# A change to a kernel

A Trainium2 kernel in Tile for eight cores. Each change is traced through the code before it is run; then its result is given, and at the end why.

## The inputs

From the reference program:

~~~python
kernel_name = 'mk_seq_preln_d1_jaxref_r4_40e712'
~~~

The reference program's inputs, by name, type and shape, before any split over the cores:

~~~text
L0_attn_x: bfloat16 [8, 512, 256]
L0_attn_ln1_w: bfloat16 [256]
L0_attn_ln1_b: bfloat16 [256]
L0_attn_q_w: bfloat16 [64, 256]
L0_attn_q_b: bfloat16 [64]
L0_attn_k_w: bfloat16 [64, 256]
L0_attn_k_b: bfloat16 [64]
L0_attn_v_w: bfloat16 [256, 256]
L0_attn_v_b: bfloat16 [256]
L0_attn_o_w: bfloat16 [256, 256]
L0_attn_o_b: bfloat16 [256]
L0_attn_ln2_w: bfloat16 [256]
L0_attn_ln2_b: bfloat16 [256]
L0_attn_f1_w: bfloat16 [1024, 256]
L0_attn_f1_b: bfloat16 [1024]
L0_attn_f2_w: bfloat16 [256, 1024]
L0_attn_f2_b: bfloat16 [256]
L0_ffn_W_fc: bfloat16 [1024, 256]
L0_ffn_ln_w: bfloat16 [1024]
L0_ffn_ln_b: bfloat16 [1024]
L0_ffn_W_proj: bfloat16 [256, 1024]
~~~

## The kernel

This version passes the check below.

~~~python
from contextlib import ExitStack
import concourse.bass as bass
import concourse.tile as tile
from concourse import mybir
from concourse.libnrt import get_dma_mask_from_physical, logical_to_physical_core_id
FP = mybir.dt.float32
BF = mybir.dt.bfloat16
ACT = mybir.ActivationFunctionType
ALU = mybir.AluOpType
AX = mybir.AxisListType
PSUM = bass.MemoryType.PSUM
GROUP = [list(range(8))]
EPS = 1e-5
CORES = ("core_a", "core_b", "hbm")
def input_shard_spec():
    return {
        "L0_attn_x": (CORES, None, None),
        "L0_attn_f1_w": (CORES, None),
        "L0_attn_f1_b": (CORES,),
        "L0_attn_f2_w": (None, CORES),
        "L0_ffn_W_fc": (CORES, None),
        "L0_ffn_W_proj": (None, CORES),
        "L0_ffn_ln_w": (CORES,),
        "L0_ffn_ln_b": (CORES,),
    }
def kernel(tc, ins, outs):
    nc = tc.nc
    with (
        tc.tile_pool(name="const", bufs=1) as cp,
        tc.tile_pool(name="work", bufs=2) as wp,
        tc.tile_pool(name="ptr", bufs=2, space=PSUM) as ptr,
        tc.tile_pool(name="pmm", bufs=4, space=PSUM) as pmm,
        tc.tile_pool(name="psm", bufs=2, space=PSUM) as psm,
    ):
        body(tc, nc, ins, outs, cp, wp, ptr, pmm, psm)
class InOrder:
    def __init__(self, tc, eng):
        self.tc, self.eng, self.last = tc, eng, None
    def pin(self, ins):
        if self.last is not None:
            self.tc.add_manual_dep(
                ins.ins, self.last.ins.name,
                mybir.DependencyInfo(mybir.DependencyClass.NoSync, mybir.DependencyReason.DATA),
                reason="keep_in_program_order",
            )
        self.last = ins
        return ins
    def __getattr__(self, name):
        f = getattr(self.eng, name)
        def call(*a, **k):
            return self.pin(f(*a, **k))
        return call
def body(tc, nc, ins, outs, cp, wp, ptr, pmm, psm):
    out = outs[0]
    x = ins["L0_attn_x"]
    g = lambda n: ins["L0_attn_" + n]
    V, S, G, T, Y = (InOrder(tc, e) for e in (nc.vector, nc.scalar, nc.gpsimd, nc.tensor, nc.sync))
    plan = []
    st8 = {}
    def at(t, fn, *a):
        plan.append((t, len(plan), fn, a))
    ident = cp.tile([128, 128], BF, name="ident")
    G.memset(ident[:], 1.0)
    G.affine_select(out=ident[:], in_=ident[:], compare_op=ALU.is_equal, fill=0.0, base=0,
                    pattern=[[1, 128]], channel_multiplier=-1)
    nhalf = cp.tile([128, 4], FP, name="nhalf")
    V.memset(nhalf[:], -0.5)
    ones = cp.tile([128, 128], BF, name="ones")
    V.memset(ones[:], 1.0)
    onesf = cp.tile([128, 128], FP, name="onesf")
    V.memset(onesf[:], 1.0)
    vt = cp.tile([128, 4, 257], BF, name="vt")
    V.memset(vt[:, :, 256:257], 1.0)
    xs = cp.tile([128, 4, 256], BF, name="xs")
    xsrc = x[0, :, :].rearrange("(c p) d -> p c d", p=128)
    ow = cp.tile([128, 2, 256], BF, name="ow")
    vw = cp.tile([128, 2, 256], BF, name="vw")
    qk = cp.tile([128, 256], BF, name="qk")
    f1n = cp.tile([128, 256], BF, name="f1n")
    f2n = cp.tile([128, 2, 128], BF, name="f2n")
    fpn = cp.tile([128, 2, 256], BF, name="fpn")
    obr = cp.tile([128, 256], BF, name="obr")
    f2br = cp.tile([128, 256], BF, name="f2br")
    va = cp.tile([128, 5], BF, name="va")
    vo = cp.tile([128, 2], BF, name="vo")
    vb = cp.tile([128, 7], BF, name="vb")
    def col(t, i, v, n, eng):
        eng.dma_start(t[:, i:i + n], v[:].rearrange("(k p) -> p k", k=n))
    with nc.allow_non_contiguous_dma(reason="vector columns"):
        Y.dma_start(xs[:, 0, :], xsrc[:, 0, :])
        Y.dma_start(qk[0:64, :], g("q_w")[:, :])
        Y.dma_start(qk[64:128, :], g("k_w")[:, :])
        Y.dma_start(ow[:], g("o_w")[:, :].rearrange("(k p) d -> p k d", p=128))
        Y.dma_start(vw[:], g("v_w")[:, :].rearrange("(k p) d -> p k d", p=128))
        Y.dma_start(xs[:, 1, :], xsrc[:, 1, :])
        col(vo, 0, g("v_b"), 2, Y)
        Y.dma_start(xs[:, 2, :], xsrc[:, 2, :])
        Y.dma_start(xs[:, 3, :], xsrc[:, 3, :])
        Y.dma_start(f1n[:], g("f1_w")[:, :])
        Y.dma_start(f2n[:], g("f2_w")[:, :].rearrange("(k p) h -> p k h", p=128))
        Y.dma_start(obr[:], g("o_b")[:].unsqueeze(0).to_broadcast([128, 256]))
        col(vb, 0, g("ln2_w"), 2, Y)
        col(vb, 2, g("ln2_b"), 2, Y)
        col(vb, 4, g("f1_b"), 1, Y)
        col(vb, 5, ins["L0_ffn_ln_w"], 1, Y)
        col(vb, 6, ins["L0_ffn_ln_b"], 1, Y)
        Y.dma_start(fpn[:, 0, :], ins["L0_ffn_W_fc"][:, :])
        Y.dma_start(fpn[:, 1, :].rearrange("p (k h) -> p k h", k=2),
                    ins["L0_ffn_W_proj"][:, :].rearrange("(k p) h -> p k h", p=128))
        Y.dma_start(f2br[:], g("f2_b")[:].unsqueeze(0).to_broadcast([128, 256]))
        col(va, 0, g("ln1_w"), 2, G)
        col(va, 2, g("ln1_b"), 2, G)
        G.dma_start(va[0:64, 4:5], g("q_b")[:].unsqueeze(1))
        G.dma_start(va[64:128, 4:5], g("k_b")[:].unsqueeze(1))
    mask = cp.tile([128, 128], BF, name="mask")
    identf = cp.tile([128, 128], FP, name="identf")
    def mk_mask():
        G.affine_select(out=mask[:], in_=ones[:], compare_op=ALU.is_ge, fill=0.0, base=0,
                        pattern=[[1, 128]], channel_multiplier=-1)
    gs = cp.tile([128, 2], FP, name="gs")
    gr = cp.tile([128, 8, 2], FP, name="gr")
    m1f = cp.tile([128, 257], FP, name="m1f")
    w12f = cp.tile([128, 8, 257], FP, name="w12f")
    m2f = cp.tile([128, 260], FP, name="m2f")
    w34f = cp.tile([128, 8, 260], FP, name="w34f")
    m1, w12, m2, w34 = (t[:].bitcast(BF) for t in (m1f, w12f, m2f, w34f))
    o = [cp.tile([128, 256], BF, name=f"o{c}") for c in range(4)]
    every = [cp.tile([128, 8, 256], BF, name=f"every{c}") for c in range(4)]
    vaf = cp.tile([128, 6], FP, name="vaf")
    vbf = cp.tile([128, 7], FP, name="vbf")
    qkT = cp.tile([128, 2, 128], BF, name="qkT")
    woT = cp.tile([128, 2, 256], BF, name="woT")
    wvo = cp.tile([128, 2, 256], BF, name="wvo")
    vbo = cp.tile([1, 256], BF, name="vbo")
    def four(shape, dt, nm, n=4):
        return [cp.tile(shape, dt, name=f"{nm}{c}") for c in range(n)]
    xn = four([128, 256], BF, "xn")
    y0 = four([128, 256], BF, "y0")
    xf = four([128, 256], BF, "xf")
    y1 = four([128, 256], FP, "y1")
    res = four([128, 256], FP, "res")
    hn = four([128, 256], BF, "hn")
    x1 = four([128, 256], FP, "x1")
    x1l = four([128, 256], FP, "x1l")
    zn = four([128, 256], BF, "zn")
    xnT = four([128, 2, 128], BF, "xnT")
    hnT = four([128, 2, 256], BF, "hnT", 2)
    znT = four([128, 2, 256], BF, "znT", 2)
    phq = four([64, 128], BF, "phq")
    phk = four([64, 128], BF, "phk")
    g1 = four([128, 8, 256], BF, "g1", 2)
    g2 = four([128, 8, 256], BF, "g2", 2)
    g2s = four([128, 8, 256], BF, "g2s", 2)
    mv0 = four([128, 2], FP, "mv0")
    mv1 = four([128, 2], FP, "mv1")
    mv2 = four([128, 2], FP, "mv2")
    tt = four([128, 4], FP, "tt")
    rs = four([128, 5], FP, "rs")
    csr = cp.tile([128, 256], FP, name="csr")
    lbr = cp.tile([128, 256], FP, name="lbr")
    with ExitStack() as stack:
        def enter():
            st8["cc"] = stack.enter_context(tc.collective(
                replica_groups=GROUP, sems=7,
                shared_outs=[gr[:], w12f[:], w34f[:]] + [e[:] for e in every]))
            for one in st8["cc"].barrier_signals:
                if one.engine == mybir.EngineType.Pool:
                    tc.add_manual_dep(one, G.last.ins.name,
                                      mybir.DependencyInfo(mybir.DependencyClass.NoSync, mybir.DependencyReason.DATA),
                                      reason="keep_in_program_order")
        def bcast(i, dst, src):
            cc = st8["cc"]
            inc = cc.remote_dma_broadcast_einops(dst, src, remote_sem=cc.sems[i], repeat="R p f -> S p R f")
            G.pin(cc.last_trigger)
            cc.wait_inc(cc.sems[i], inc, acquire=[dst])
        def power(c, i):
            G.tensor_tensor(rs[c][:, i:i + 1], tt[c][:, i:i + 1], nhalf[:, 0:1], ALU.pow)
        def bn(src, nm, c):
            st = st8["bn", nm, c] = wp.tile([128, 6], FP, name="bn" + nm, bufs=4)
            V.bn_stats(st[:], src)
        def ag(mv, nm, c, i, m_=1.0, a_=EPS):
            V.bn_aggr(mv[:], st8["bn", nm, c][:])
            V.tensor_scalar(tt[c][:, i:i + 1], mv[:, 1:2], m_, a_, ALU.mult, ALU.add)
        def va_cast():
            V.tensor_copy(vaf[:, 0:5], va[:])
            V.tensor_scalar(vaf[:, 5:6], va[:, 4:5], 1.0, None, ALU.add)
        def vb_cast():
            V.tensor_copy(vbf[:], vb[:])
        def tr2(src):
            p = ptr.tile([128, 2, 128], BF, name="p", tag="tr")
            for k in range(2):
                T.transpose(p[:, k, :], src(k), ident[:])
            return p
        def wo_t(k):
            st8["wo", k] = tr2(lambda m: ow[:, m, k * 128:(k + 1) * 128])
        def wo_e(k):
            S.copy(woT[:, k, :].rearrange("p (m f) -> p m f", m=2), st8["wo", k][:])
        def qk_t():
            st8["qk"] = tr2(lambda k: qk[:, k * 128:(k + 1) * 128])
        def qk_e():
            S.copy(qkT[:], st8["qk"][:])
        def wvo_m():
            for d in range(2):
                p = st8["wvo", d] = pmm.tile([128, 256], FP, name="pw", tag="mm")
                for k in range(2):
                    T.matmul(p[:], vw[:, k, d * 128:(d + 1) * 128], woT[:, k, :], start=k == 0, stop=k == 1)
        def wvo_e():
            S.copy(wvo[:, 0, :], st8["wvo", 0][:])
            V.tensor_copy(wvo[:, 1, :], st8["wvo", 1][:])
        def vbo_m():
            pb = st8["vbo"] = psm.tile([1, 256], FP, name="pb", tag="sm")
            for k in range(2):
                T.matmul(pb[:], vo[:, k:k + 1], woT[:, k, :], start=k == 0, stop=k == 1)
        def vbo_e():
            S.copy(vbo[:], st8["vbo"][:])
        def bn0(c):
            bn(xs[:, c, :], "a", c)
        def ag0(c):
            ag(mv0[c], "a", c, 0, 1.0 + EPS, EPS * EPS)
        def ag0b(c):
            V.tensor_scalar(tt[c][:, 1:2], mv0[c][:, 1:2], EPS, None, ALU.add)
        def xn_(c):
            V.tensor_scalar(xn[c][:], xs[:, c, :], mv0[c][:, 0:1], rs[c][:, 0:1], ALU.subtract, ALU.mult)
        def nm_(c):
            V.tensor_scalar(rs[c][:, 4:5], mv0[c][:, 0:1], rs[c][:, 1:2], -1.0, ALU.mult, ALU.mult)
        def y0_(c):
            S.activation(y0[c][:], xs[:, c, :], ACT.Identity, bias=rs[c][:, 4:5], scale=rs[c][:, 1:2])
        def y0_add(c):
            G.tensor_tensor(y0[c][:], y0[c][:], obr[:], ALU.add)
        def xf_add(c):
            G.tensor_tensor(xf[c][:], xs[:, c, :], f2br[:], ALU.add)
        def xn_t(c):
            st8["xn", c] = tr2(lambda k: xn[c][:, k * 128:(k + 1) * 128])
        def xn_e(c):
            p = st8["xn", c]
            V.tensor_scalar(xnT[c][:, 0, :], p[:, 0, :], vaf[:, 0:1], vaf[:, 2:3], ALU.mult, ALU.add)
            S.activation(xnT[c][:, 1, :], p[:, 1, :], ACT.Identity, bias=vaf[:, 3:4], scale=vaf[:, 1:2])
        def qk_m(c):
            pq = st8["pq", c] = pmm.tile([128, 128], FP, name="pq", tag="mm")
            for k in range(2):
                T.matmul(pq[:], qkT[:, k, :], xnT[c][:, k, :], start=k == 0, stop=k == 1)
        def exp_(c):
            pq = st8["pq", c]
            e = st8["e", c] = wp.tile([128, 128], BF, name="e", bufs=4)
            S.activation(e[:], pq[:], ACT.Exp, bias=vaf[:, 4:5])
            z = st8["z", c] = wp.tile([128, 128], BF, name="z", bufs=4)
            S.activation(z[:], pq[:], ACT.Identity, bias=vaf[:, 5:6])
        def phi_(c):
            e, z = st8["e", c], st8["z", c]
            V.scalar_tensor_tensor(phq[c][:], e[0:64, :], 1.0, z[0:64, :], ALU.min, ALU.max)
            V.scalar_tensor_tensor(phk[c][:], e[64:128, :], 1.0, z[64:128, :], ALU.min, ALU.max)
        def v_m(c):
            p = st8["pv", c] = pmm.tile([128, 256], FP, name="pv", tag="mm")
            for k in range(2):
                T.matmul(p[:], xnT[c][:, k, :], wvo[:, k, :], start=k == 0, stop=False)
            T.matmul(p[:], ones[0:1, 0:128], vbo[:], start=False, stop=True)
        def v_e(c):
            S.copy(vt[:, c, 0:256], st8["pv", c][:])
        def sc_m(c):
            ps = st8["ps", c] = pmm.tile([128, 4, 128], FP, name="ps", tag="mm")
            for j in range(c, -1, -1):
                T.matmul(ps[:, j, :], phk[j][:], phq[c][:], start=True, stop=True)
        def sc_e(c):
            ps = st8["ps", c]
            sc = st8["sc", c] = wp.tile([128, 4, 128], BF, name="sc", bufs=4)
            V.tensor_tensor(sc[:, c, :], ps[:, c, :], mask[:], ALU.mult)
            if c:
                S.copy(sc[:, 0:c, :], ps[:, 0:c, :])
        def av_m(c):
            sc = st8["sc", c]
            pa = st8["pa", c] = pmm.tile([128, 257], FP, name="pa", tag="mm")
            for j in range(c + 1):
                T.matmul(pa[:], sc[:, j, :], vt[:, j, :], start=j == 0, stop=j == c)
        def den_(c):
            pa = st8["pa", c]
            d = st8["den", c] = wp.tile([128, 2], FP, name="den", bufs=4)
            V.tensor_scalar(d[:, 0:1], pa[:, 256:257], 1e-6, None, ALU.add)
            V.reciprocal(d[:, 1:2], d[:, 0:1])
        def y1_(c):
            V.scalar_tensor_tensor(y1[c][:], st8["pa", c][:, 0:256], st8["den", c][:, 1:2], y0[c][:], ALU.mult, ALU.add)
        def bn1(c):
            bn(y1[c][:], "b", c)
        def ag1(c):
            ag(mv1[c], "b", c, 2)
        def res_(c):
            G.tensor_tensor(res[c][:], xf[c][:], y1[c][:], ALU.add)
        def hn_(c):
            V.tensor_scalar(hn[c][:], y1[c][:], mv1[c][:, 0:1], rs[c][:, 2:3], ALU.subtract, ALU.mult)
        def hn_t(c):
            st8["hn", c] = tr2(lambda k: hn[c][:, k * 128:(k + 1) * 128])
        def hn_e(c):
            S.copy(hnT[c // 2][:, :, (c % 2) * 128:(c % 2 + 1) * 128], st8["hn", c][:])
        def f1_t():
            st8["f1"] = tr2(lambda k: f1n[:, k * 128:(k + 1) * 128])
        def f1_e():
            u = st8["f1u"] = wp.tile([128, 2, 128], BF, name="f1u")
            S.copy(u[:], st8["f1"][:])
        def f1_s():
            for k in range(2):
                V.tensor_scalar(m1[:, k * 128:(k + 1) * 128], st8["f1u"][:, k, :], vbf[:, k:k + 1], None, ALU.mult)
        def f1_b():
            pb = psm.tile([128, 1], FP, name="pb", tag="sm")
            for k in range(2):
                T.matmul(pb[:], st8["f1u"][:, k, :], vb[:, 2 + k:3 + k], start=k == 0, stop=k == 1)
            V.tensor_tensor(m1f[:, 256:257], pb[:], vbf[:, 4:5], ALU.add)
        def f2_t():
            st8["f2"] = tr2(lambda m: f2n[:, m, :])
        def f2_e():
            S.copy(m1[:, 256:512].rearrange("p (m f) -> p m f", m=2), st8["f2"][:])
        def gamma_sum():
            for i in range(2):
                j = wp.tile([128, 256], BF, name="junk")
                S.activation(j[:], fpn[:, i, :], ACT.Abs, accum_out=gs[:, i:i + 1])
        def q_g():
            gt = st8["gt"] = wp.tile([128, 2], FP, name="gt")
            V.tensor_reduce(gt[:], gr[:].rearrange("p r a -> p a r"), axis=AX.X, op=ALU.add)
            pg = st8["pg"] = psm.tile([128, 2], FP, name="pg", tag="sm")
            T.matmul(pg[:], onesf[:], gt[:], start=True, stop=True)
        def q_q():
            pg = st8["pg"]
            th = wp.tile([128, 2, 2], FP, name="th")
            n = 0.5 / (1024 * 256)
            V.tensor_scalar(th[:, 0, :], pg[:], n, 0.5e-6, ALU.mult, ALU.add)
            V.tensor_scalar(th[:, 1, :], pg[:], -n, -0.5e-6, ALU.mult, ALU.add)
            a = wp.tile([128, 2, 256], BF, name="a")
            q = st8["q"] = wp.tile([128, 2, 256], BF, name="q")
            for i in range(2):
                V.tensor_scalar(a[:, i, :], fpn[:, i, :], th[:, 1, i:i + 1], None, ALU.is_lt)
                V.scalar_tensor_tensor(q[:, i, :], fpn[:, i, :], th[:, 0, i:i + 1], a[:, i, :], ALU.is_gt, ALU.subtract)
        def q_t():
            q = st8["q"]
            st8["q0"] = tr2(lambda k: q[:, 0, k * 128:(k + 1) * 128])
            st8["q1"] = tr2(lambda k: q[:, 1, k * 128:(k + 1) * 128])
        def q_e():
            S.copy(m2[:, 0:256].rearrange("p (m f) -> p m f", m=2), st8["q0"][:])
            pu = st8["pu"] = wp.tile([128, 2, 128], BF, name="pu")
            V.tensor_copy(pu[:], st8["q1"][:])
            V.tensor_scalar(m2[:, 256:512].rearrange("p (m f) -> p m f", m=2), pu[:], vbf[:, 5:6], None, ALU.mult)
        def q_c():
            pc = psm.tile([128, 2, 2], FP, name="pc", tag="sm")
            for m in range(2):
                T.matmul(pc[:, m, :], st8["pu"][:, m, :], vb[:, 5:7], start=True, stop=True)
            V.tensor_copy(m2f[:, 256:260], pc[:].rearrange("p a b -> p (a b)"))
        def rows_m():
            V.tensor_copy(identf[:], ident[:])
            ct = wp.tile([128, 4], FP, name="ct")
            V.tensor_reduce(ct[:], w34f[:, :, 256:260].rearrange("p r a -> p a r"), axis=AX.X, op=ALU.add)
            pr = st8["pr"] = psm.tile([128, 2, 2, 128], FP, name="pr", tag="sm")
            for t in range(2):
                for m in range(2):
                    T.matmul(pr[:, t, m, :], ct[:, 2 * m + t:2 * m + t + 1].to_broadcast([128, 128]), identf[:],
                             start=True, stop=True)
        def rows_e():
            S.copy(csr[:], st8["pr"][:, 0, :, :].rearrange("p a b -> p (a b)"))
            S.copy(lbr[:], st8["pr"][:, 1, :, :].rearrange("p a b -> p (a b)"))
        def f1_up(h, b):
            p = pmm.tile([128, 256], FP, name="pf", tag="mm")
            for k in range(2):
                T.matmul(p[:], w12[:, b, k * 128:(k + 1) * 128], hnT[h][:, k, :], start=k == 0, stop=k == 1)
            S.activation(g1[h][:, b, :], p[:], ACT.Gelu, bias=w12f[:, b, 256:257])
        def f1_down(c):
            h, cs = c // 2, slice((c % 2) * 128, (c % 2 + 1) * 128)
            p = st8["pd", c] = pmm.tile([128, 256], FP, name="pf2", tag="mm")
            for b in range(8):
                T.matmul(p[:], g1[h][:, b, cs], w12[:, b, 256:512], start=b == 0, stop=b == 7)
        def x1_(c):
            V.tensor_tensor(x1[c][:], st8["pd", c][:], res[c][:], ALU.add)
        def bn2(c):
            bn(x1[c][:], "c", c)
        def ag2(c):
            ag(mv2[c], "c", c, 3)
        def zn_(c):
            V.tensor_scalar(zn[c][:], x1[c][:], mv2[c][:, 0:1], rs[c][:, 3:4], ALU.subtract, ALU.mult)
        def zn_t(c):
            st8["zn", c] = tr2(lambda k: zn[c][:, k * 128:(k + 1) * 128])
        def zn_e(c):
            V.tensor_copy(znT[c // 2][:, :, (c % 2) * 128:(c % 2 + 1) * 128], st8["zn", c][:])
        def lb_add(c):
            G.tensor_tensor(x1l[c][:], x1[c][:], lbr[:], ALU.add)
        def f2_up(h, b):
            p = pmm.tile([128, 2, 256], FP, name="pg2", tag="mm")
            for bb in range(2):
                for k in range(2):
                    T.matmul(p[:, bb, :], w34[:, b + bb, k * 128:(k + 1) * 128], znT[h][:, k, :], start=k == 0, stop=k == 1)
            S.activation(g2[h][:, b:b + 2, :], p[:], ACT.Gelu)
        def sq(h, b):
            V.tensor_tensor(g2s[h][:, b:b + 2, :], g2[h][:, b:b + 2, :], g2[h][:, b:b + 2, :], ALU.mult)
        def f2_down(c):
            h, cs = c // 2, slice((c % 2) * 128, (c % 2 + 1) * 128)
            psq = st8["psq", c] = psm.tile([128, 2], FP, name="psq", tag="sm")
            for b in range(8):
                T.matmul(psq[:, 0:1], g2[h][:, b, cs], ones[:, 0:1], start=b == 0, stop=b == 7)
            for b in range(8):
                T.matmul(psq[:, 1:2], g2s[h][:, b, cs], ones[:, 0:1], start=b == 0, stop=b == 7)
            p = st8["pp", c] = pmm.tile([128, 256], FP, name="pp", tag="mm")
            for b in range(8):
                T.matmul(p[:], g2[h][:, b, cs], w34[:, b, 256:512], start=b == 0, stop=b == 7)
        def var_(c):
            psq = st8["psq", c]
            q2 = st8["q2", c] = wp.tile([128, 4], FP, name="q2", bufs=4)
            V.tensor_scalar(q2[:, 3:4], psq[:, 0:1], -1.0 / 1024, None, ALU.mult)
            V.tensor_tensor(q2[:, 0:1], q2[:, 3:4], q2[:, 3:4], ALU.mult)
            V.scalar_tensor_tensor(q2[:, 1:2], psq[:, 1:2], 1.0 / 1024, q2[:, 0:1], ALU.mult, ALU.subtract)
            V.tensor_scalar(q2[:, 2:3], q2[:, 1:2], 0.0, EPS, ALU.max, ALU.add)
        def vp_(c):
            q2 = st8["q2", c]
            rr = st8["rr", c] = wp.tile([128, 2], FP, name="rr", bufs=4)
            if c < 2:
                G.tensor_tensor(rr[:, 0:1], q2[:, 2:3], nhalf[:, 0:1], ALU.pow)
            else:
                S.activation(rr[:, 1:2], q2[:, 2:3], ACT.Ln)
                S.activation(rr[:, 0:1], rr[:, 1:2], ACT.Exp, scale=-0.5)
        def o_(c):
            t = wp.tile([128, 256], FP, name="t")
            V.scalar_tensor_tensor(t[:], csr[:], st8["q2", c][:, 3:4], st8["pp", c][:], ALU.mult, ALU.add)
            V.scalar_tensor_tensor(o[c][:], t[:], st8["rr", c][:, 0:1], x1l[c][:], ALU.mult, ALU.add)
        def ln_load():
            S.preload_act_table_set("natural_log_exp_and_others")
        def gelu_load():
            S.preload_act_table_set("gelu_and_others")
        def tail():
            cc = st8["cc"]
            for arm in tc.SwitchCoreId([mybir.EngineType.Pool, mybir.EngineType.SP], n=128):
                rank = arm.logical % 8
                if rank:
                    to = logical_to_physical_core_id(arm.logical - rank)
                    mask_ = get_dma_mask_from_physical(int(arm), to)
                    for c in range(4):
                        cc.remote_dma(every[c][:, rank, :], o[c][:], remote_sem=cc.sems[3 + c], pid=to % 8,
                                      routing_id=arm.pa.rid, dma_engine_mask=mask_)
                else:
                    inc = 0
                    for r in range(1, 8):
                        frm = logical_to_physical_core_id(arm.logical + r)
                        inc += get_dma_mask_from_physical(frm, int(arm)).bit_count()
                    for c in range(4):
                        rows_ = slice(c * 128, (c + 1) * 128)
                        cc.wait_inc(cc.sems[3 + c], inc, acquire=[every[c][:]])
                        nc.sync.dma_start(out[0, rows_, :], o[c][:])
                        nc.sync.dma_start(out[1:8, rows_, :].rearrange("r p d -> p r d"), every[c][:, 1:8, :])
        at(3.6, wo_t, 0)
        at(3.65, wo_t, 1)
        at(3.9, wo_e, 0)
        at(3.9, wo_e, 1)
        at(3.95, wvo_m)
        at(3.0, va_cast)
        at(3.3, qk_t)
        at(3.6, qk_e)
        at(4.0, vbo_m)
        at(4.25, wvo_e)
        at(4.3, vbo_e)
        at(2.9, mk_mask)
        LAG = 1.2
        for c in range(4):
            u = LAG * c
            at(2.2 + u, bn0, c)
            at(2.5 + u, ag0, c)
            at(2.8 + u, ag0b, c)
            at(2.8 + u, power, c, 0)
            at(3.4 + u, power, c, 1)
            at(3.4 + u, xn_, c)
            at(3.8 + u, xn_t, c)
            at(4.2 + u, xn_e, c)
            at(4.6 + u, qk_m, c)
            at(4.8 + u, v_m, c)
            at(4.95 + u, exp_, c)
            at(5.3 + u, v_e, c)
            at(5.35 + u, phi_, c)
            at(5.38 + u, nm_, c)
            at(5.4 + u, y0_, c)
            at(5.7 + u, y0_add, c)
            at(5.75 + u, sc_m, c)
            at(6.0 + u, sc_e, c)
            at(6.4 + u, av_m, c)
            at(6.8 + u, den_, c)
            at(7.0 + u, y1_, c)
            at(7.4 + u, bn1, c)
            at(7.7 + u, ag1, c)
            at(7.5 + u, xf_add, c)
            at(8.0 + u, power, c, 2)
            at(8.1 + u, res_, c)
            at(8.6 + u, hn_, c)
            at(9.0 + u, hn_t, c)
            at(9.3 + u, hn_e, c)
        at(5.6, f1_t)
        at(5.65, f2_t)
        at(5.9, f1_e)
        at(6.1, f2_e)
        at(6.2, vb_cast)
        at(6.3, f1_s)
        at(6.4, f1_b)
        at(6.7, bcast, 1, w12f[:], m1f[:])
        at(6.9, gamma_sum)
        at(7.8, bcast, 0, gr[:], gs[:])
        at(12.0, q_g)
        at(12.4, q_q)
        at(13.6, q_t)
        at(13.9, q_e)
        at(14.3, q_c)
        at(14.8, bcast, 2, w34f[:], m2f[:])
        for b in range(8):
            at(11.0 + 0.35 * b, f1_up, 0, b)
            at(14.0 + 0.35 * b, f1_up, 1, b)
        for c in range(4):
            u = (c % 2) * 1.1 + (c // 2) * 2.6
            at(16.8 + u, f1_down, c)
            at(17.9 + u, x1_, c)
            at(18.2 + u, bn2, c)
            at(18.5 + u, ag2, c)
            at(18.7 + u, power, c, 3)
            at(19.3 + u, zn_, c)
            at(19.8 + u, zn_t, c)
            at(20.1 + u, zn_e, c)
        at(19.85, rows_m)
        at(20.2, rows_e)
        for c in range(4):
            at(21.0 + c, lb_add, c)
        for h in range(2):
            for b in range(0, 8, 2):
                at(21.5 + 0.3 * b + 2.6 * h, f2_up, h, b)
                at(22.0 + 0.3 * b + 2.6 * h, sq, h, b)
        for c in range(4):
            u = 1.5 * c
            at(27.0 + u, f2_down, c)
            at(28.0 + u, var_, c)
            at(28.1 + u, vp_, c)
            at(28.2 + u, o_, c)
        at(30.5, ln_load)
        at(10.0, gelu_load)
        at(99.0, tail)
        at(4.0, enter)
        for _, _, fn, a in sorted(plan, key=lambda e: e[:2]):
            fn(*a)
~~~

## The check

Each version is built for the chip and then run in the instruction-level simulator with its race detector on. The run must end, and the outputs must be finite and agree with the reference within bounds. A version can fail by a data race, a semaphore race, a deadlock, NaN or inf, wrong values, a read of memory that it has not written, or a refusal by the build. The simulator fills memory that was never written with NaN and refuses most reads of bytes that still belong to an earlier tile. Tile gives a tile its slot at its first write; tiles of one tag take their slots in the order in which the code first writes them, while other ready work may be reordered; a deadlock over slots is found when the kernel is built.

## Change 1, to the kernel above

~~~diff
--- before.py
+++ after.py
@@ -299,10 +299,11 @@
             for k in range(2):
                 V.tensor_scalar(m1[:, k * 128:(k + 1) * 128], st8["f1u"][:, k, :], vbf[:, k:k + 1], None, ALU.mult)
         def f1_b():
-            pb = psm.tile([128, 1], FP, name="pb", tag="sm")
+            pb = st8["f1b"] = psm.tile([128, 1], FP, name="pb", tag="sm")
             for k in range(2):
                 T.matmul(pb[:], st8["f1u"][:, k, :], vb[:, 2 + k:3 + k], start=k == 0, stop=k == 1)
-            V.tensor_tensor(m1f[:, 256:257], pb[:], vbf[:, 4:5], ALU.add)
+        def f1_bv():
+            V.tensor_tensor(m1f[:, 256:257], st8["f1b"][:], vbf[:, 4:5], ALU.add)
         def f2_t():
             st8["f2"] = tr2(lambda m: f2n[:, m, :])
         def f2_e():
@@ -314,6 +315,8 @@
         def q_g():
             gt = st8["gt"] = wp.tile([128, 2], FP, name="gt")
             V.tensor_reduce(gt[:], gr[:].rearrange("p r a -> p a r"), axis=AX.X, op=ALU.add)
+        def q_gm():
+            gt = st8["gt"]
             pg = st8["pg"] = psm.tile([128, 2], FP, name="pg", tag="sm")
             T.matmul(pg[:], onesf[:], gt[:], start=True, stop=True)
         def q_q():
@@ -337,14 +340,18 @@
             V.tensor_copy(pu[:], st8["q1"][:])
             V.tensor_scalar(m2[:, 256:512].rearrange("p (m f) -> p m f", m=2), pu[:], vbf[:, 5:6], None, ALU.mult)
         def q_c():
-            pc = psm.tile([128, 2, 2], FP, name="pc", tag="sm")
+            pc = st8["pc"] = psm.tile([128, 2, 2], FP, name="pc", tag="sm")
             for m in range(2):
                 T.matmul(pc[:, m, :], st8["pu"][:, m, :], vb[:, 5:7], start=True, stop=True)
-            V.tensor_copy(m2f[:, 256:260], pc[:].rearrange("p a b -> p (a b)"))
+        def q_cv():
+            V.tensor_copy(m2f[:, 256:260], st8["pc"][:].rearrange("p a b -> p (a b)"))
+        def identf_():
+            V.tensor_copy(identf[:], ident[:])
+        def rows_v():
+            ct = st8["ct"] = wp.tile([128, 4], FP, name="ct")
+            V.tensor_reduce(ct[:], w34f[:, :, 256:260].rearrange("p r a -> p a r"), axis=AX.X, op=ALU.add)
         def rows_m():
-            V.tensor_copy(identf[:], ident[:])
-            ct = wp.tile([128, 4], FP, name="ct")
-            V.tensor_reduce(ct[:], w34f[:, :, 256:260].rearrange("p r a -> p a r"), axis=AX.X, op=ALU.add)
+            ct = st8["ct"]
             pr = st8["pr"] = psm.tile([128, 2, 2, 128], FP, name="pr", tag="sm")
             for t in range(2):
                 for m in range(2):
@@ -354,10 +361,11 @@
             S.copy(csr[:], st8["pr"][:, 0, :, :].rearrange("p a b -> p (a b)"))
             S.copy(lbr[:], st8["pr"][:, 1, :, :].rearrange("p a b -> p (a b)"))
         def f1_up(h, b):
-            p = pmm.tile([128, 256], FP, name="pf", tag="mm")
+            p = st8["pf", h, b] = pmm.tile([128, 256], FP, name="pf", tag="mm")
             for k in range(2):
                 T.matmul(p[:], w12[:, b, k * 128:(k + 1) * 128], hnT[h][:, k, :], start=k == 0, stop=k == 1)
-            S.activation(g1[h][:, b, :], p[:], ACT.Gelu, bias=w12f[:, b, 256:257])
+        def g1_(h, b):
+            S.activation(g1[h][:, b, :], st8["pf", h, b][:], ACT.Gelu, bias=w12f[:, b, 256:257])
         def f1_down(c):
             h, cs = c // 2, slice((c % 2) * 128, (c % 2 + 1) * 128)
             p = st8["pd", c] = pmm.tile([128, 256], FP, name="pf2", tag="mm")
@@ -378,11 +386,12 @@
         def lb_add(c):
             G.tensor_tensor(x1l[c][:], x1[c][:], lbr[:], ALU.add)
         def f2_up(h, b):
-            p = pmm.tile([128, 2, 256], FP, name="pg2", tag="mm")
+            p = st8["pg2", h, b] = pmm.tile([128, 2, 256], FP, name="pg2", tag="mm")
             for bb in range(2):
                 for k in range(2):
                     T.matmul(p[:, bb, :], w34[:, b + bb, k * 128:(k + 1) * 128], znT[h][:, k, :], start=k == 0, stop=k == 1)
-            S.activation(g2[h][:, b:b + 2, :], p[:], ACT.Gelu)
+        def g2_(h, b):
+            S.activation(g2[h][:, b:b + 2, :], st8["pg2", h, b][:], ACT.Gelu)
         def sq(h, b):
             V.tensor_tensor(g2s[h][:, b:b + 2, :], g2[h][:, b:b + 2, :], g2[h][:, b:b + 2, :], ALU.mult)
         def f2_down(c):
@@ -489,18 +498,22 @@
         at(6.2, vb_cast)
         at(6.3, f1_s)
         at(6.4, f1_b)
+        at(6.45, f1_bv)
         at(6.7, bcast, 1, w12f[:], m1f[:])
         at(6.9, gamma_sum)
         at(7.8, bcast, 0, gr[:], gs[:])
         at(12.0, q_g)
+        at(12.2, q_gm)
         at(12.4, q_q)
         at(13.6, q_t)
         at(13.9, q_e)
         at(14.3, q_c)
+        at(14.4, q_cv)
         at(14.8, bcast, 2, w34f[:], m2f[:])
         for b in range(8):
-            at(11.0 + 0.35 * b, f1_up, 0, b)
-            at(14.0 + 0.35 * b, f1_up, 1, b)
+            for h in range(2):
+                at(11.0 + 0.35 * b + 3 * h, f1_up, h, b)
+                at(11.3 + 0.35 * b + 3 * h, g1_, h, b)
         for c in range(4):
             u = (c % 2) * 1.1 + (c // 2) * 2.6
             at(16.8 + u, f1_down, c)
@@ -511,6 +524,8 @@
             at(19.3 + u, zn_, c)
             at(19.8 + u, zn_t, c)
             at(20.1 + u, zn_e, c)
+        at(15.0, identf_)
+        at(19.8, rows_v)
         at(19.85, rows_m)
         at(20.2, rows_e)
         for c in range(4):
@@ -518,6 +533,7 @@
         for h in range(2):
             for b in range(0, 8, 2):
                 at(21.5 + 0.3 * b + 2.6 * h, f2_up, h, b)
+                at(21.8 + 0.3 * b + 2.6 * h, g2_, h, b)
                 at(22.0 + 0.3 * b + 2.6 * h, sq, h, b)
         for c in range(4):
             u = 1.5 * c
~~~

### Trace

1. The diff, in order:
 - `f1_b` stores its "sm" tile as `st8["f1b"]`; new `f1_bv` (V) writes `m1f[:, 256:257]` at 6.45.
 - `q_g` keeps the reduction into `gt`; new `q_gm` (T) makes the "sm" tile `pg` at 12.2.
 - `q_c` stores `st8["pc"]`; new `q_cv` (V) writes `m2f[:, 256:260]` at 14.4.
 - `rows_m` is split in three: `identf_` (V, 15.0), `rows_v` (V, 19.8, work tile `ct`), `rows_m` (T, 19.85, "sm" tile `pr`).
 - `f1_up` keeps its matmuls and stores `st8["pf", h, b]` ("mm"); new `g1_` (S) reads it 0.3 later.
 - `f2_up` stores `st8["pg2", h, b]` ("mm"); new `g2_` (S) reads it 0.3 later.
 - `at` lines place the new functions; the `f1_up` loop is renested with `3 * h`.

2. Slot rules. PSUM pools: `ptr` 2 + `pmm` 4 + `psm` 2 tiles, none above one 2 KiB bank (`pg2` is 2*256*4 = 2048 bytes; `pr` is 2*2*128*4 = 2048). That makes 8 banks, the number per partition the Trainium skill's PSUM page gives. Each engine follows plan order through `pin`. A deadlock over these PSUM slots would need a tile whose first write stands, on T, ahead of work that the releases of all the tiles then holding its tag's slots depend on.

3. `f1_b`/`f1_bv`. Is `m1f[:, 256:257]` still written before it is sent? Plan: `f1_e` 5.9, `f2_e` 6.1, `vb_cast` 6.2, `f1_s` 6.3, `f1_b` 6.4, `f1_bv` 6.45, `bcast 1` 6.7. The writer is traced before the broadcast that reads `m1f[:]`, so the dependency remains a true read-after-write. `vbf[:, 4:5]` comes from `vb_cast`. The key "f1b" is set at 6.4 and read at 6.45. The earlier "sm" tile, `vbo`, is written at 4.0 and read at 4.3. Operands: one PSUM input, one SBUF input, on V, which is legal. Closed by 6.45 < 6.7.

4. `q_g`/`q_gm`. `gt` is written on V at 12.0 by the reduction of `gr`, after `bcast 0` at 7.8 with `acquire=[dst]`. `q_gm` reads it on T at 12.2, and `q_q` reads `st8["pg"]` at 12.4. T now meets `f1_up(0, 3)` at 12.05 ahead of the `pg` matmul, where it came after before. Can that block? `f1_up(0, 3)` needs `w12` from `bcast 1` (6.7), `hnT[0]` (`hn_e(1)` at 9.3 + 1.2 = 10.5), and an "mm" slot; none depends on `pg`. No cycle locally, and none across cores either, since broadcasts 1 and 0 both depend only on work placed before 7.8. `gt` has the tag of its name and is allocated once.

5. `q_c`/`q_cv`. `pu` is written by `q_e` at 13.9; `q_c` 14.3 writes both `pc[:, m, :]` columns for m = 0, 1; `q_cv` 14.4 copies four floats; `bcast 2` at 14.8 reads `m2f[:]`. Bytes: `m2` columns 0:512 BF occupy floats 0:256, and 256:260 come from `q_cv`, so all 260 are written first. T between 14.3 and 14.4 has `f1_up(1, 1)` at 14.35, independent of `pc`. Closed.

6. `rows_m`. Is `identf` written before the matmul reads it? `identf_` on V at 15.0 copies `ident`, written by G at the start; `rows_m` is at 19.85. `ct`: `rows_v` at 19.8 reduces `w34f[:, :, 256:260]`, after `bcast 2` at 14.8; key "ct" is set before 19.85. `zn_t(0)` at 19.8 sits on T between, needing only `zn(0)` at 19.3 and a "tr" slot. `pr` is read by `rows_e` at 20.2, then `lb_add(0)` at 21.0 reads `lbr`. Both names exist on time.

7. "sm" order in full: vbo 4.0 (read 4.3), f1b 6.4 (6.45), pg 12.2 (12.4), pc 14.3 (14.4), pr 19.85 (20.2), psq0 27.0 (28.0), psq1 28.5 (29.5), psq2 30.0 (31.0), psq3 31.5 (32.5). At most one is open at a time in plan order, with two slots. No hold-up.

8. `f1_up`/`g1_` loop. h=0: f1_up at 11.0, 11.35, 11.7, ..., 13.45; g1_ at 11.3, 11.65, 12.0, ..., 13.75. h=1: f1_up 14.0 ... 16.45; g1_ 14.3 ... 16.75. Gap 0.3 against a step of 0.35, so each tile's reader stands ahead of the next tile's writer and one "pf" is open at a time. Keys: `st8["pf", h, b]` is set by the same (h, b). Earlier "mm" tile `pa(3)` is written at 10.0 and read by `y1_(3)` at 10.6, so nothing lingers. S neighbours: `hn_e(2)` 11.7 and `hn_e(3)` 12.9 stand between g1_ calls; their T producers, `hn_t` at 11.4 and 12.6, need a "tr" slot and `hn` only. For h=1, `hnT[1]` is complete at 12.9, before 14.0. The bias `w12f[:, b, 256:257]` is float 256 of each rank's block, received at 6.7.

9. Does `f1_down` see all of `g1`? `f1_down(0)` at 16.8 reads `g1[0]`, done at 13.75; `f1_down(1)` 17.9 likewise. `f1_down(2)` at 19.4 and (3) at 20.5 read `g1[1]`, done at 16.75. A write traced after its read would have given unwritten memory; 16.75 < 19.4 excludes that. The `pd` tiles: written 16.8, 17.9, 19.4, 20.5; read 17.9, 19.0, 20.5, 21.6.

10. `f2_up`/`g2_`. h=0, b = 0, 2, 4, 6: f2_up 21.5, 22.1, 22.7, 23.3; g2_ 21.8, 22.4, 23.0, 23.6; sq 22.0, 22.6, 23.2, 23.8. h=1: f2_up 24.1 ... 25.9; g2_ 24.4 ... 26.2; sq 24.6 ... 26.4. Could `sq` read `g2` before it is written? Each g2_ is 0.2 ahead of its sq. With `pd(3)` open until 21.6 and `pg2(0, 0)` from 21.5, two of four slots are held. `znT[0]` is complete with `zn_e(1)` at 21.2, `znT[1]` with `zn_e(3)` at 20.1 + 3.7 = 23.8, before 24.1. `f2_down(0)` at 27.0 follows the last `sq`. S reads `p` of shape [128, 2, 256] into the equal slice `b:b + 2`.

11. Table and accumulation effects. `gelu_load` at 10.0 precedes the first g1_; `ln_load` at 30.5 follows the last g2_ at 26.2, so no Gelu lands after the switch. In `pg2`, two groups share a bank (bb = 0, 1), run one after the other on disjoint columns; the PSUM page of the Trainium skill says a later `first_mm` clears bits, not data, so group 0's finished sums survive. No matmul of group 0 follows. S reads only after all four matmuls, through the tile's dependency.

12. Weighing: every moved consumer is traced after its producer and before the next reader, keys match, and no pool gains more open tiles than slots. The riskiest new access is the deferred `f1_bv` write of `m1f` ahead of the broadcast, closed by `at(6.45, f1_bv)` standing before `at(6.7, bcast, 1, ...)`. The forecast is that it passes.

Verdict before the run: it passes the check (chance of passing: 95 in 100).

### Result

The version passed the check.

## Why change 1 passed

A near version read memory that it had not written, or went out of bounds:

~~~text
concourse.bass_interp.WorkerFailure: Worker process crashed during simulation: 1 (exit code 1), 2 (exit code 1), 3 (exit code 1), 4 (exit code 1), 5 (exit code 1), 6 (exit code 1), 7 (exit code 1), 8 (exit code 1)
Worker 1 raised RuntimeError: Attempt to read data for sbuf tensor vbf_173 (id: 40) accessed memory that's uninitialized
(The other workers' errors are in this exception's `raised`, and on stderr.)
~~~

From that version to this one (the hunks that bear on the fault; 6 others are left out):

~~~diff
--- before.py
+++ after.py
@@ -13,24 +13,4 @@
 EPS = 1e-5
 CORES = ("core_a", "core_b", "hbm")
-AFTER = {"gelu_load": "exp_.3", "ln_load": "f2_up.1.6", "enter": "power.0.0"}
-ORDER = """
-bn0.0 ag0.0 mk_mask ag0b.0 va_cast power.0.0 qk_t qk_e power.0.1 xn_.0 wo_t.0 wo_t.1 wo_e.0 nm_.0 bn0.1
-wo_e.1 xn_t.0 y0_.0 vbo_m ag0.1 bn0.2 xn_e.0 wvo_m power.1.0 vbo_e bn0.3 wvo_e xn_.1 qk_m.0 ag0.3 f1_t
-y0_add.0 xn_t.1 exp_.0 ag0b.3 ag0b.1 v_m.0 ag0.2 power.3.0 xn_e.1 f1_e phi_.0 power.2.0 qk_m.1 v_e.0
-xn_.3 f1_b f2_t power.1.1 ag0b.2 vb_cast sc_m.0 exp_.1 xn_.2 v_m.1 f1_s power.3.1 gamma_sum sc_e.0
-power.2.1 nm_.1 xn_t.2 phi_.1 av_m.0 xf_add.0 f2_e xn_e.2 sc_m.1 den_.0 qk_m.2 bcast.1 sc_e.1 v_e.1
-bcast.0 xf_add.1 y1_.0 xn_t.3 y0_.1 nm_.2 av_m.1 bn1.0 res_.0 exp_.2 xn_e.3 v_m.2 ag1.0 y0_add.1 den_.1
-y0_.2 phi_.2 v_m.3 power.0.2 q_g v_e.2 nm_.3 y1_.1 y0_add.2 qk_m.3 y0_.3 hn_.0 sc_m.2 exp_.3 res_.1 bn1.1
-hn_t.0 sc_e.2 ag1.1 y0_add.3 hn_e.0 phi_.3 av_m.2 v_e.3 q_q power.1.2 sc_m.3 xf_add.2 sc_e.3 xf_add.3 q_t
-q_e den_.2 hn_.1 hn_t.1 q_c av_m.3 hn_e.1 y1_.2 bn1.2 f1_up.0.4 res_.2 den_.3 f1_up.0.1 ag1.2 bcast.2
-y1_.3 f1_up.0.0 power.2.2 f1_up.0.7 bn1.3 f1_up.0.2 res_.3 hn_.2 f1_up.0.3 ag1.3 f1_up.0.5 power.3.2
-f1_up.0.6 hn_t.2 f1_down.0 hn_.3 rows_m hn_e.2 hn_t.3 f1_down.1 hn_e.3 x1_.0 bn2.0 f1_up.1.4 f1_up.1.1
-x1_.1 f1_up.1.2 ag2.0 f1_up.1.0 bn2.1 f1_up.1.3 power.0.3 ag2.1 zn_.0 power.1.3 f1_up.1.6 rows_e zn_t.0
-f1_up.1.5 zn_.1 f1_up.1.7 zn_e.0 lb_add.0 zn_t.1 f1_down.3 zn_e.1 lb_add.1 f1_down.2 x1_.3 bn2.3 lb_add.3
-f2_up.0.0 ag2.3 x1_.2 f2_up.0.4 power.3.3 bn2.2 f2_up.0.2 lb_add.2 ag2.2 f2_up.0.6 sq.0.0 power.2.3 zn_.3
-sq.0.4 zn_t.3 zn_.2 zn_e.3 sq.0.2 zn_t.2 f2_down.0 sq.0.6 zn_e.2 var_.0 vp_.0 f2_up.1.4 o_.0 f2_up.1.2
-f2_up.1.0 sq.1.4 f2_up.1.6 sq.1.2 f2_down.1 var_.1 sq.1.0 f2_down.2 vp_.1 sq.1.6 o_.1 var_.2 f2_down.3
-var_.3 vp_.2 o_.2 vp_.3 o_.3
-""".split()
 def input_shard_spec():
     return {
@@ -320,8 +300,9 @@
                 V.tensor_scalar(m1[:, k * 128:(k + 1) * 128], st8["f1u"][:, k, :], vbf[:, k:k + 1], None, ALU.mult)
         def f1_b():
-            pb = psm.tile([128, 1], FP, name="pb", tag="sm")
+            pb = st8["f1b"] = psm.tile([128, 1], FP, name="pb", tag="sm")
             for k in range(2):
                 T.matmul(pb[:], st8["f1u"][:, k, :], vb[:, 2 + k:3 + k], start=k == 0, stop=k == 1)
-            V.tensor_tensor(m1f[:, 256:257], pb[:], vbf[:, 4:5], ALU.add)
+        def f1_bv():
+            V.tensor_tensor(m1f[:, 256:257], st8["f1b"][:], vbf[:, 4:5], ALU.add)
         def f2_t():
             st8["f2"] = tr2(lambda m: f2n[:, m, :])
@@ -510,16 +499,20 @@
         at(6.3, f1_s)
         at(6.4, f1_b)
+        at(6.45, f1_bv)
         at(6.7, bcast, 1, w12f[:], m1f[:])
         at(6.9, gamma_sum)
         at(7.8, bcast, 0, gr[:], gs[:])
         at(12.0, q_g)
+        at(12.2, q_gm)
         at(12.4, q_q)
         at(13.6, q_t)
         at(13.9, q_e)
         at(14.3, q_c)
+        at(14.4, q_cv)
         at(14.8, bcast, 2, w34f[:], m2f[:])
         for b in range(8):
-            at(11.0 + 0.35 * b, f1_up, 0, b)
-            at(14.0 + 0.35 * b, f1_up, 1, b)
+            for h in range(2):
+                at(11.0 + 0.35 * b + 3 * h, f1_up, h, b)
+                at(11.3 + 0.35 * b + 3 * h, g1_, h, b)
         for c in range(4):
             u = (c % 2) * 1.1 + (c // 2) * 2.6
@@ -550,9 +546,4 @@
         at(99.0, tail)
         at(4.0, enter)
-        rank_of = {n: i for i, n in enumerate(ORDER)}
-        def turn(e):
-            key = ".".join([e[2].__name__] + [str(v) for v in e[3] if isinstance(v, int)])
-            after = AFTER.get(key)
-            return rank_of[after] + 0.5 if after else rank_of.get(key, e[0] + 1e4)
-        for _, _, fn, a in sorted(plan, key=turn):
+        for _, _, fn, a in sorted(plan, key=lambda e: e[:2]):
             fn(*a)
~~~

The easiest break is the read of `vbf[:, 4:5]`, the bias that `f1_bv` adds into `m1f[:, 256:257]`. Only `vb_cast` writes `vbf`. From the code, a read gets a dependency on a write that was traced earlier, and `V` keeps program order, so `vb_cast` must be traced first. Here `at(6.2, vb_cast)`, `at(6.3, f1_s)`, `at(6.4, f1_b)`, `at(6.45, f1_bv)` under `sorted(plan, key=lambda e: e[:2])` give that order, and `bcast 1` at 6.7 sends `m1f` only afterwards.

The near version sorted by `rank_of`, built from `ORDER`, which reads "f1_b f2_t power.1.1 ag0b.2 vb_cast". Its `f1_b` still held the `V.tensor_tensor` that reads `vbf[:, 4:5]`, so that add came ahead of the cast on the same engine. The message names `vbf_173` as uninitialized. The other readers, `f1_s` and `q_e`, stand after `vb_cast` in `ORDER`, so the add in `f1_b` is the read, though the message does not print the instruction.

The other split functions keep producer before consumer: `q_g` before `q_gm` before `q_q`, `f1_up` before `g1_`, `f2_up` before `g2_` and then `sq`, `q_c` before `q_cv` before `bcast 2`, `identf_` and `rows_v` before `rows_m`.

On a chip. No chip run of this version is shown, and a pass in the simulator leaves that open.

The trace in hindsight. The forecast was right. Step 3 decided it: it lists `vb_cast` 6.2 before `f1_bv` 6.45 and names `vb_cast` as the source of `vbf[:, 4:5]`, the very read that failed in the near version. It then closed on 6.45 < 6.7, and step 12 repeated that, so the write of `m1f` ahead of the send was called the riskiest access; the near run instead exposed the 6.2 before 6.45 order.

Step 6 is false in one detail: "`zn_t(0)` at 19.8 sits on T between". `zn_t(0)` and `rows_v` both have 19.8, and `zn_t(0)` was appended first, so it precedes `rows_v`; the conclusion is unaffected.

The slot counts in steps 7, 8 and 10 recount correctly, and the pass settles the deadlock question in steps 2 and 4.

To carry over. When a function is split or the plan is re-sorted in a kernel whose dependencies come from trace order, check for every operand, small bias columns included, that its writer is traced before the moved read.
